# A change to a kernel

A Trainium2 kernel in raw Bass. Each change is traced through the code before it is run; then its result is given, and at the end why.

## The inputs

The reference program's inputs, by name, type and shape:

~~~text
x: float32 [384, 1024]
src: int32 [6528]
dst: int32 [6528]
edge_type_5: int32 [6528]
L0_gnn_edge_type_weights: float32 [4]
L0_gnn_wq: float32 [1024, 1024]
L0_gnn_bq: float32 [1024]
L0_gnn_wk: float32 [1024, 1024]
L0_gnn_bk: float32 [1024]
L0_gnn_wv: float32 [1024, 1024]
L0_gnn_bv: float32 [1024]
L0_gnn_wiq: float32 [1024, 1024]
L0_gnn_biq: float32 [1024]
L0_gnn_wik: float32 [1024, 1024]
L0_gnn_bik: float32 [1024]
L0_gnn_wiv: float32 [1024, 1024]
L0_gnn_biv: float32 [1024]
L0_gnn_wo: float32 [1024, 1024]
L0_gnn_bo: float32 [1024]
~~~

## The kernel

This version passes the check below. Parts that the changes do not touch are left out, as marked.

~~~python
from contextlib import ExitStack
import numpy as np
import concourse.bass as bass
from concourse import mybir
F32 = mybir.dt.float32
F32R = mybir.dt.float32r
F16 = mybir.dt.float16
BF16 = mybir.dt.bfloat16
I32 = mybir.dt.int32
ALU = mybir.AluOpType
ACT = mybir.ActivationFunctionType
P = 128
N = 384
F = 1024
H = 16
D = F // H
NT = N // P
KT = F // P
PAIRS = H // 2
E = 6528
ET = E // P
EG = 4
GROUPS = -(-ET // EG)
DST_ROW = 64
NW = 3 + 3 + 1
SLABS = NW * KT
HALF = 512
GS = F // HALF
KS = KT // GS
RAW = 3
RING = 4
AHEAD = RING - 1
EPS = 1e-5
LOW = -3.0e38
SCALE = 1.0 / float(np.sqrt(D))
UNWRITTEN = -1.0
assert SCALE == 0.125 and H * D == F and ET * P == E
V0, VV0, Q0, K0, QK0, O0 = 0, KT, 2 * KT, 3 * KT, 4 * KT, 6 * KT
BQ, BK, BV, BIQ, BIK, BIV = (n * KT for n in range(6))
WARM = [18, 4, 0, 2]
TILES_AHEAD = 3
UNITS_FROM = 2
CHAIN = (NT + ET) // 2
LATE = CHAIN - NT
UNIT_ORDER = [6, 0, 7, 1, 8, 2, 9, 3, 10, 4, 11, 5, 12]
assert 2 * CHAIN == NT + ET and LATE == 6 * EG and sorted(UNIT_ORDER) == list(range(GROUPS))
LO_ALL = QK0 + TILES_AHEAD + 3
def tiles_of(group):
    return range(group * EG, min((group + 1) * EG, ET))
def gat_kernel(nc, slabs, x, edge_cols, edge_rows, edge_weights, biases, bo, out):
    with ExitStack() as ctx:
        def sb(name, shape, dt):
            return ctx.enter_context(nc.sbuf_tensor(name, shape, dt))
        def sem(name):
            return ctx.enter_context(nc.semaphore(name))
        x_sb = sb("x_sb", [P, NT, F], F32)
        a_hi = sb("a_hi", [P, KT, N], F32R)
        a_lo = sb("a_lo", [P, KT, N], F32R)
        b_hi = sb("b_hi", [P, KT, N], F32R)
        b_lo = sb("b_lo", [P, KT, N], F32R)
        c_hi = sb("c_hi", [P, KT, N], F32R)
        c_lo = sb("c_lo", [P, KT, N], F32R)
        v2 = sb("v2", [P, NT, PAIRS, 4, D], F32R)
        raw = sb("raw", [P, RAW, F], F32)
        w_hi = sb("w_hi", [P, RING, F], F32R)
        w_lo = sb("w_lo", [P, RING, F], F32R)
        q2_hi = sb("q2_hi", [P, 2, N], F32R)
# ... lines 68 to 94 left out
        above = sb("above", [P, P], F16)
        ident = sb("ident", [P, P], F32)
        ew = sb("ew", [P, 4], F32)
        sp = sb("sp", [P, 5, 4], F32)
# ... lines 99 to 106 left out
        row_inv = sb("row_inv", [P, 2, 2 * NT], F32)
        y = x_sb
        mask = work[:, 0:NT * N].rearrange("p (t n) -> p t n", n=N)
        half_sum = work[:, NT * N:(NT + 1) * N]
        bo_sb = work2[:, 0:F]
        head_out = work2[:, NT * N:(NT + 1) * N]
        probs = [[prob[:, 0], prob[:, 1]],
                 [prob[:, 2], work2[:, 0:NT * N].rearrange("p (t n) -> p t n", n=N)]]
        mask_late = prob[:, 1]
        mask_part = prob[:, 0]
        cells = [nc.dram_tensor(f"cells{c}", (N * N + P, 1), F32) for c in range(2)]
        key_rows = nc.dram_tensor("key_rows", (1, E), F32)
        def key_copy(pos):
            first, n = [(work2, 0), (work2, 4), (work2, 8), (work, 0), (work, 4), (work, 8), (prob, 19), (prob, 23),
                        (prob, 3), (prob, 7), (prob, 11), (prob, 15), (prob, 0)][pos], len(tiles_of(UNIT_ORDER[pos])) * P
            flat = prob[:, :, :, :].rearrange("p a t n -> p (a t n)") if first[0] is prob else first[0]
            return flat[:, first[1] * P:first[1] * P + n]
        def cell_rows(c):
            return cells[c][0:N * N, :].rearrange("(t p n) a -> p t (n a)", p=P, n=N)
        banks = ctx.enter_context(nc.psum_tensor("banks", [P, 8, HALF], F32))
        bank = [banks[:, i, :] for i in range(8)]
        h_bank = [bank[4], bank[7], bank[3], bank[5], bank[0], bank[1], bank[2], bank[4]]
        tile_bank = bank[6:8]
        v2_bank = [bank[3:6], bank[0:3]]
        pair_bank = bank[6]
        head_bank = bank[7]
        cut = HALF + HALF // 2
        out_pieces = [(0, n, slice(0, HALF), bank[b][:, :]) for n, b in enumerate((6, 3, 4))]
        out_pieces += [(1, n, slice(HALF, F), bank[b][:, :]) for n, b in enumerate((5, 0))]
        out_pieces += [(1, 2, slice(HALF, cut), bank[1][:, 0:cut - HALF]), (1, 2, slice(cut, F), bank[2][:, 0:F - cut])]
        edges_in, rows_in, small_in, y_in = sem("edges_in"), sem("rows_in"), sem("small_in"), sem("y_in")
        ew_in = sem("ew_in")
        x_in = [[sem(f"x_in{t}_{b}") for b in range(2)] for t in range(NT)]
        slab_in = [sem(f"slab_in{r}") for r in range(RAW)]
        const_step, iota_ok, above_ok = sem("const_step"), sem("iota_ok"), sem("above_ok")
        dump_ok, ident_ok, fill_ok = sem("dump_ok"), sem("ident_ok"), sem("fill_ok")
        edge_step, rows_ok, key_row_ok, keys_out, later_ok, value_ok = (
            sem("edge_step"), sem("rows_ok"), sem("key_row_ok"), sem("keys_out"), sem("later_ok"), sem("value_ok"))
        keys_in = [sem(f"keys_in{i}") for i in range(GROUPS)]
        value_step, live_ok, cell_ok = sem("value_step"), sem("live_ok"), sem("cell_ok")
        filled = sem("filled")
        scattered = [sem(f"scattered{c}") for c in range(2)]
        mask_in = sem("mask_in")
        sp_step, sp_in, sp_exp, sp_ln, sp_ok = sem("sp_step"), sem("sp_in"), sem("sp_exp"), sem("sp_ln"), sem("sp_ok")
        mask_step, mask_ok = sem("mask_step"), sem("mask_ok")
        stats_step, stats_agg, var_ok, rstd_ok, shift_ok, h_ok = (
            sem("stats_step"), sem("stats_agg"), sem("var_ok"), sem("rstd_ok"), sem("shift_ok"), sem("h_ok"))
        h_step, h_last_ok = sem("h_step"), sem("h_last_ok")
        h_turned, h_hi, h_lo = sem("h_turned"), sem("h_hi"), sem("h_lo")
        half_hi, half_lo, early_hi = sem("half_hi"), sem("half_lo"), sem("early_hi")
        slab_hi, slab_lo, slab_lo_dve, slab_used = sem("slab_hi"), sem("slab_lo"), sem("slab_lo_dve"), sem("slab_used")
        tile_hi, tile_lo = sem("tile_hi"), sem("tile_lo")
        v2_done, v2_hi, v2_lo = sem("v2_done"), sem("v2_hi"), sem("v2_lo")
        score_done, masked = sem("score_done"), sem("masked")
        exp_done, inv_ok, prob_ok = sem("exp_done"), sem("inv_ok"), sem("prob_ok")
        pt_done, pt_done_high = sem("pt_done"), sem("pt_done_high")
        pt_hi_ok, pt_lo_ok = sem("pt_hi_ok"), sem("pt_lo_ok")
        head_done, half_ok, head_sum, head_hi, head_lo = (
            sem("head_done"), sem("half_ok"), sem("head_sum"), sem("head_hi"), sem("head_lo"))
        y_ok, out_done, out_ok, stored = sem("y_ok"), sem("out_done"), sem("out_ok"), sem("stored")
        def score_bank(c):
            return bank[c]
        def in_halves(h):
            return h < H - 4
        def pt_place(h, m):
            if not in_halves(h):
                return bank[m][:, 0:N]
            own = slice(h % 2 * NT * D, (h % 2 + 1) * NT * D)
            return banks[:, 2 * m:2 * m + 2, own].rearrange("p x (n d) -> p x n d", d=D)
        def pt_as_placed(pt, h, m):
            return pt[:, m, :].rearrange("p (n x d) -> p x n d", x=2, d=D) if in_halves(h) else pt[:, m, :]
        block = ctx.enter_context(nc.Block())
        def tile_place(t):
            stage, j = t // KT, t % KT
            if stage < 3:
                hi, lo, b = [(b_hi, b_lo, BV), (b_hi, b_lo, BQ), (c_hi, c_lo, BK)][stage]
                return hi[:, j, :], lo[:, j, :], b + j, tile_bank[t % 2]
            pair = (t - 3 * KT) // 2
            hi, lo, b = [(q2_hi, q2_lo, BIQ), (k2_hi, k2_lo, BIK)][t % 2]
            return hi[:, pair % 2, :], lo[:, pair % 2, :], b + pair, bank[7] if t - 3 * KT in (1, 3, 5) else pair_bank
        def split_place(s):
            j = s - O0 - KS
            if j < 0:
                return w_hi[:, s % RING, :], w_lo[:, s % RING, :]
            hi, lo = (b_hi, b_lo) if j < 3 else (c_hi, c_lo)
            part = slice(j % 3 * F, (j % 3 + 1) * F)
            return tuple(a[:, :, :].rearrange("p k n -> p (k n)")[:, part] for a in (hi, lo))
        def wait_split_place(eng, s):
            if s >= O0 + KS:
                eng.wait_ge(slab_used, O0)
            elif s >= RING:
                eng.wait_ge(slab_used, s - RING + 1)
        def lo_by_vector(s):
            return 2 <= s < LO_ALL
        def lo_count(s):
            return sum(lo_by_vector(r) == lo_by_vector(s) for r in range(s + 1))
        def wait_lo(eng, s):
            eng.wait_ge(slab_lo_dve if lo_by_vector(s) else slab_lo, lo_count(s))
        def slabs_of_step(j):
            return [range(38 + 2 * j, 39 + 2 * j), range(39 + 2 * j, 40 + 2 * j)] if j < PAIRS - 2 else [
                range(50 + 3 * (j - 6), 51 + 3 * (j - 6)), range(51 + 3 * (j - 6), 53 + 3 * (j - 6))]
        def chunk_at(j, n, x):
            return 6 * j + 2 * n + x
        def slab_of(t):
            return t if t < KT else t + KT
        def rows_of(h):
            own = (h % 2) * D
            return slice(own, own + D), slice(D - own, 2 * D - own)
# ... lines 215 to 217 left out
        def _(sp_eng):
            for t in range(NT):
                sp_eng.dma_start(x_sb[:, t, 0:HALF], x[t * P:(t + 1) * P, 0:HALF]).then_inc(x_in[t][0], 16)
            def load_keys(pos):
                unit = UNIT_ORDER[pos]
                part = key_rows[0:1, unit * EG * P:(unit * EG + len(tiles_of(unit))) * P]
                sp_eng.dma_start(key_copy(pos), part.to_broadcast([P, len(tiles_of(unit)) * P])).then_inc(
                    keys_in[pos], 16)
            for s in range(SLABS):
                if s >= RAW:
                    wait_lo(sp_eng, s - RAW)
                    if s == RAW:
                        sp_eng.wait_ge(half_lo, 1)
                if s == 0:
                    sp_eng.wait_ge(x_in[0][0], 16)
                sp_eng.dma_start(raw[:, s % RAW, :], slabs[s]).then_inc(slab_in[s % RAW], 16)
                if s == 1:
                    sp_eng.dma_start(ew[:], edge_weights.rearrange("(a n) -> a n", a=1).to_broadcast([P, 4])).then_inc(
# ... lines 236 to 257 left out
                if s == Q0 + 2:
                    sp_eng.wait_ge(h_turned, KT)
                    sp_eng.wait_ge(later_ok, 3 * EG)
                    for t in range(NT):
# ... lines 262 to 266 left out
            sp_eng.wait_ge(stored, 16 * len(out_pieces))
        @block.gpsimd
        def _(pool):
            nc.gpsimd.iota(iota[:], pattern=[[1, N]], base=0, channel_multiplier=0,
                           allow_small_or_imprecise_dtypes=True).then_inc(iota_ok, 1)
            nc.gpsimd.memset(above[:], 1.0).then_inc(const_step, 1)
            nc.gpsimd.memset(ident[:], 0.0).then_inc(const_step, 1)
            nc.gpsimd.memset(minus_half[:], -0.5).then_inc(const_step, 1)
            nc.gpsimd.iota(dump[:], pattern=[[0, ET]], base=N * N, channel_multiplier=1,
                           allow_small_or_imprecise_dtypes=True).then_inc(dump_ok, 1)
            for t in range(NT):
                nc.gpsimd.iota(self_cell[:, t:t + 1], pattern=[[0, 1]], base=t * P * (N + 1),
                               channel_multiplier=N + 1).then_inc(dump_ok, 1)
            pool.wait_ge(const_step, 3)
            nc.gpsimd.affine_select(out=above[:], in_=above[:], compare_op=ALU.is_gt, fill=0.0,
                                    base=0, pattern=[[1, P]], channel_multiplier=-1).then_inc(above_ok, 1)
            nc.gpsimd.affine_select(out=ident[:], in_=ident[:], compare_op=ALU.not_equal, fill=1.0,
                                    base=0, pattern=[[-1, P]], channel_multiplier=1).then_inc(ident_ok, 1)
            for c in range(2):
                nc.gpsimd.memset(prob[:, c], (LOW, UNWRITTEN)[c]).then_inc(fill_ok, 1)
            for t in range(NT):
                pool.wait_ge(var_ok, t + 1)
                nc.gpsimd.tensor_tensor(rstd[:, t:t + 1], var_eps[:, t:t + 1], minus_half[:, 0:1],
                                        ALU.pow).then_inc(rstd_ok, 1)
            def split_lo(s):
                pool.wait_ge(slab_hi, s)
                hi, lo = split_place(s)
                nc.gpsimd.tensor_tensor(lo, raw[:, s % RAW, :], hi.bitcast(F32), ALU.subtract).then_inc(slab_lo, 1)
            def pair_lo_part(pair):
                pool.wait_ge(head_hi, pair + 1)
                nc.gpsimd.tensor_tensor(a_lo[:, pair, :], head_out, a_hi[:, pair, :].bitcast(F32),
                                        ALU.subtract).then_inc(head_lo, 1)
            pool.wait_ge(early_hi, 1)
            nc.gpsimd.tensor_tensor(w_lo[:, 0, HALF:F], raw[:, 0, HALF:F], w_hi[:, 0, HALF:F].bitcast(F32),
                                    ALU.subtract).then_inc(slab_lo, 1)
            def scatter(i, c):
                if i == 0:
                    pool.wait_ge(filled, 32)
                    pool.wait_ge(sp_ok, 1)
                    pool.wait_ge(dump_ok, 1 + NT)
                else:
                    pool.wait_ge(scattered[c], 16 * i)
                if c == 0 and i < NT:
                    nc.gpsimd.indirect_dma_start(
                        out=cells[0][:, :], out_offset=bass.IndirectOffsetOnAxis(ap=self_cell[:, i:i + 1], axis=0),
                        in_=sp[:, 1, 3:4], in_offset=None).then_inc(scattered[0], 16)
                    return
                t = i - NT if c == 0 else LATE + i
                pool.wait_ge(value_ok, 1)
                pool.wait_ge(cell_ok, UNIT_ORDER.index(t // EG) + 1)
                nc.gpsimd.indirect_dma_start(
                    out=cells[c][:, :], out_offset=bass.IndirectOffsetOnAxis(ap=cell[:, t:t + 1], axis=0),
                    in_=value[:, t:t + 1], in_offset=None).then_inc(scattered[c], 16)
            split_lo(1)
            pool.wait_ge(rows_in, 32)
            nc.gpsimd.tensor_copy(rows[:], rows_i[:]).then_inc(rows_ok, 1)
            pool.wait_ge(rows_ok, 1)
            nc.gpsimd.tensor_scalar(key_row[:], rows[:, 0, :], float(N), 0.0, ALU.mult, ALU.add).then_inc(rows_ok, 1)
            pool.wait_ge(rows_ok, 2)
            nc.gpsimd.tensor_tensor(key_row[:], key_row[:], rows[:, 1, :], ALU.add).then_inc(key_row_ok, 1)
            done = 0
            while done < 2 * CHAIN:
# ... lines 329 to 333 left out
            def norm_part(j, n):
                for x in range(2):
                    c = 2 * n + x
                    pool.wait_ge(inv_ok, chunk_at(j, n, x) + 1)
                    nc.gpsimd.tensor_scalar(probs[j % 2][x][:, n, :], probs[j % 2][x][:, n, :],
                                            row_inv[:, j % 2, c:c + 1], 1.0, ALU.mult, ALU.mult).then_inc(prob_ok, 1)
# ... lines 340 to 357 left out
        def _(act):
            def split_hi(s):
                act.wait_ge(slab_in[s % RAW], 16 * (s // RAW + 1))
                wait_split_place(act, s)
                nc.scalar.activation(split_place(s)[0], raw[:, s % RAW, :], ACT.Copy).then_inc(slab_hi, 1)
            def tile_hi_part(t):
                hi, _, b, psum = tile_place(t)
                act.wait_ge(slab_used, slab_of(t) + 1)
                nc.scalar.activation(hi, psum[:, 0:N], ACT.Identity, bias=bias[:, b:b + 1]).then_inc(tile_hi, 1)
            def first_slab_hi():
                half = slice(0, HALF)
                act.wait_ge(slab_in[0], 16)
                nc.scalar.activation(w_hi[:, 0, half], raw[:, 0, half], ACT.Copy).then_inc(half_hi, 1)
            def scale_last(part):
                nc.scalar.activation(x_sb[:, NT - 1, part], x_sb[:, NT - 1, part], ACT.Copy,
                                     scale=rstd[:, NT - 1:NT]).then_inc(h_ok, 1)
            for t in range(NT):
                act.dma_start(x_sb[:, t, HALF:F], x[t * P:(t + 1) * P, HALF:F]).then_inc(x_in[t][1], 16)
            for t in range(NT):
                if t == NT - 1:
                    first_slab_hi()
                if t < NT - 1:
                    act.wait_ge(shift_ok, t + 1)
                    nc.scalar.activation(x_sb[:, t, :], x_sb[:, t, :], ACT.Relu, scale=rstd[:, t:t + 1],
                                         bias=shift[:, t:t + 1]).then_inc(h_ok, 1)
                else:
                    act.wait_ge(h_step, 1)
                    act.wait_ge(rstd_ok, NT)
                    for part in (slice(0, P), slice(P, 2 * P)):
                        scale_last(part)
            for k in range(KT):
                act.wait_ge(h_turned, k + 1)
                nc.scalar.activation(a_hi[:, k, :], h_bank[k][:, 0:N], ACT.Copy).then_inc(h_hi, 1)
                if k == 0:
                    scale_last(slice(2 * P, HALF))
                if k == KT // 2 - 1:
                    split_hi(1)
            for s in range(2, AHEAD):
                split_hi(s)
            act.wait_ge(sp_in, 1)
            nc.scalar.activation(sp[:, 2, :], sp[:, 1, :], ACT.Exp).then_inc(sp_exp, 1)
            act.wait_ge(small_in, 16)
            for s in range(QK0 + TILES_AHEAD):
                if s < 2:
                    tile_hi_part(s)
                split_hi(s + AHEAD)
                if s < VV0:
                    if s >= 2:
                        tile_hi_part(s)
                    if s == 0:
                        act.wait_ge(sp_exp, 1)
                        nc.scalar.activation(sp[:, 3, :], sp[:, 2, :], ACT.Ln, bias=1.0).then_inc(sp_ln, 1)
                    if s == 2:
                        act.wait_ge(sp_ln, 1)
                        nc.scalar.activation(sp[:, 2, 0:3], minus_half[:], ACT.Exp).then_inc(sp_exp, 1)
                elif s < Q0:
                    g, k = (s - VV0) // KS, (s - VV0) % KS
                    if k == KS - 1:
                        for t in range(NT):
                            if t < NT - 1:
                                act.wait_ge(v2_done, g * (NT - 1) + t + 1)
                            else:
                                act.wait_ge(slab_used, s + 1)
                            pairs = PAIRS // GS
                            nc.scalar.activation(
                                v2[:, t, g * pairs:(g + 1) * pairs, 0:4:3, :],
                                v2_bank[g][t][:, :].rearrange("p (a b d) -> p a b d", b=2, d=D),
                                ACT.Copy).then_inc(v2_hi, 1)
                else:
                    tile_hi_part(s - KT)
            def pair_hi_part(pair):
                act.wait_ge(head_sum, 2 * pair + 2)
                nc.scalar.activation(a_hi[:, pair, :], head_out, ACT.Copy).then_inc(head_hi, 1)
            def exp_part(j, n):
                for x in range(2):
                    c = 2 * n + x
                    act.wait_ge(masked, chunk_at(j, n, x) + 1)
                    nc.scalar.activation(probs[j % 2][x][:, n, :], probs[j % 2][x][:, n, :], ACT.Exp, scale=-1.0,
                                         bias=neg_max[:, j % 2, c:c + 1],
                                         accum_out=row_sum[:, j % 2, c:c + 1]).then_inc(exp_done, 1)
            def pt_hi_part(h, m):
                if in_halves(h):
                    both = h // 2 * 2 * NT + 2 * (m + 1)
                    act.wait_ge(pt_done, both)
                    act.wait_ge(pt_done_high, both)
                else:
                    act.wait_ge(pt_done, h * NT + m + 1)
                if h >= 1:
                    act.wait_ge(head_done, h)
                nc.scalar.activation(pt_as_placed(pt_hi, h, m), pt_place(h, m), ACT.Copy).then_inc(pt_hi_ok, 1)
            def half_part(h):
                own, other = rows_of(h)
                act.wait_ge(head_done, h + 1)
                b = BIV + h // 2
                nc.scalar.activation(half_sum[own, :], head_bank[other, 0:N], ACT.Identity,
                                     bias=bias[own, b:b + 1]).then_inc(half_ok, 1)
# ... lines 454 to 493 left out
        def _(dve):
            def edge_keys():
                dve.wait_ge(edges_in, 16)
                nc.vector.tensor_copy(cols[:], cols_i[:, 0:2, :]).then_inc(edge_step, 1)
                nc.vector.tensor_scalar(type3[:], cols_i[:, 2, :], 3, None, ALU.add).then_inc(edge_step, 1)
                dve.wait_ge(edge_step, 2)
                nc.vector.scalar_tensor_tensor(key[:], cols[:, 0, :], float(N), cols[:, 1, :],
                                               op0=ALU.mult, op1=ALU.add).then_inc(edge_step, 1)
                nc.vector.tensor_scalar(cls_e[:], type3[:], 3, None, ALU.bitwise_and).then_inc(edge_step, 1)
                dve.wait_ge(dump_ok, 1)
                dve.wait_ge(edge_step, 4)
                nc.vector.tensor_tensor(key_dump[:], key[:], dump[:], ALU.subtract).then_inc(edge_step, 1)
            def edge_sign():
                dve.wait_ge(ew_in, 16)
                nc.vector.tensor_scalar(sp[:, 0, :], ew[:], -1.0, None, ALU.mult).then_inc(sp_step, 1)
                nc.vector.tensor_scalar(sp[:, 4, :], ew[:], 0.0, None, ALU.max).then_inc(sp_step, 1)
                dve.wait_ge(sp_step, 1)
                nc.vector.tensor_tensor(sp[:, 1, :], sp[:, 0, :], ew[:], ALU.min).then_inc(sp_in, 1)
            def shift_part(t):
                dve.wait_ge(rstd_ok, t + 1)
                nc.vector.scalar_tensor_tensor(shift[:, t:t + 1], mean_var[:, t, 0:1], -1.0, rstd[:, t:t + 1],
                                               op0=ALU.mult, op1=ALU.mult).then_inc(shift_ok, 1)
            def edge_unit_later(pos):
                tiles = tiles_of(UNIT_ORDER[pos])
                dve.wait_ge(keys_in[pos], 16)
                dve.wait_ge(above_ok, 1)
                for i, t in enumerate(tiles):
                    turn = pos * EG + i
                    if turn >= 2:
                        dve.wait_ge(later_ok, turn - 1)
                    nc.vector.scalar_tensor_tensor(
                        junk[:, turn % 2, :], key_copy(pos)[:, i * P:(i + 1) * P], key[:, t:t + 1], above[:],
                        op0=ALU.is_equal, op1=ALU.mult, accum_out=later[:, t:t + 1]).then_inc(later_ok, 1)
            def edge_unit_cells(pos):
                tiles = tiles_of(UNIT_ORDER[pos])
                a, b = tiles[0], tiles[-1] + 1
                dve.wait_ge(later_ok, min(pos * EG + EG, ET))
                nc.vector.scalar_tensor_tensor(live[:, a:b], later[:, a:b], 0.0, key_dump[:, a:b],
                                               op0=ALU.is_equal, op1=ALU.mult).then_inc(live_ok, 1)
                dve.wait_ge(live_ok, pos + 1)
                nc.vector.tensor_tensor(cell[:, a:b], live[:, a:b], dump[:, a:b], ALU.add).then_inc(cell_ok, 1)
            def edge_unit(pos):
                edge_unit_later(pos)
                edge_unit_cells(pos)
            def edge_values():
# ... lines 539 to 546 left out
                for c in range(1, 4):
                    last, into = value_part[:, (c - 1) % 2, :], value if c == 3 else value_part[:, c % 2, :]
                    dve.wait_ge(value_step, 2 * c - 1)
                    nc.vector.tensor_scalar(live[:], cls_e[:], float(c), sp[:, 1, c:c + 1], ALU.is_equal,
                                            ALU.mult).then_inc(value_step, 1)
                    dve.wait_ge(value_step, 2 * c)
                    nc.vector.tensor_tensor(into[:, :], live[:], last, ALU.add).then_inc(
                        value_step if c < 3 else value_ok, 1)
                dve.wait_ge(value_ok, 1)
            for t in range(NT):
                for b in range(2):
                    dve.wait_ge(x_in[t][b], 16)
                    nc.vector.bn_stats(stats[:, t, b, :], x_sb[:, t, b * HALF:(b + 1) * HALF]).then_inc(stats_step, 1)
                    if t >= 1 and b == 0:
                        shift_part(t - 1)
                dve.wait_ge(stats_step, 2 * (t + 1))
                nc.vector.bn_aggr(mean_var[:, t, :], stats[:, t, :, :]).then_inc(stats_agg, 1)
                dve.wait_ge(stats_agg, t + 1)
                nc.vector.tensor_scalar(var_eps[:, t:t + 1], mean_var[:, t, 1:2], EPS, None, ALU.add).then_inc(var_ok, 1)
            for b in range(2):
                h_last = x_sb[:, NT - 1, b * HALF:(b + 1) * HALF]
                if b == 1:
                    dve.wait_ge(rstd_ok, NT)
                nc.vector.tensor_scalar(h_last, h_last, mean_var[:, NT - 1, 0:1], 0.0, ALU.subtract,
                                        ALU.max).then_inc(h_step, 1)
            dve.wait_ge(h_step, 2)
            nc.vector.tensor_scalar(h_last, h_last, rstd[:, NT - 1:NT], None, ALU.mult).then_inc(h_last_ok, 1)
            dve.wait_ge(half_hi, 1)
            nc.vector.tensor_tensor(w_lo[:, 0, 0:HALF], raw[:, 0, 0:HALF], w_hi[:, 0, 0:HALF].bitcast(F32),
                                    ALU.subtract).then_inc(half_lo, 1)
            dve.wait_ge(slab_in[0], 16)
            nc.vector.tensor_copy(w_hi[:, 0, HALF:F], raw[:, 0, HALF:F]).then_inc(early_hi, 1)
            def tile_lo_part(t):
                hi, lo, b, psum = tile_place(t)
                dve.wait_ge(tile_hi, t + 1)
                nc.vector.scalar_tensor_tensor(lo, psum[:, 0:N], bias[:, b:b + 1], hi.bitcast(F32),
                                               op0=ALU.add, op1=ALU.subtract).then_inc(tile_lo, 1)
            def pair_lo_part(pair):
                dve.wait_ge(head_hi, pair + 1)
                nc.vector.tensor_tensor(a_lo[:, pair, :], head_out, a_hi[:, pair, :].bitcast(F32),
                                        ALU.subtract).then_inc(head_lo, 1)
            def split_lo(s):
                dve.wait_ge(slab_hi, s)
                hi, lo = split_place(s)
                nc.vector.tensor_tensor(lo, raw[:, s % RAW, :], hi.bitcast(F32), ALU.subtract).then_inc(slab_lo_dve, 1)
            def build_mask():
                dve.wait_ge(mask_in, 32)
                nc.vector.scalar_tensor_tensor(mask_part, mask_late, 0.0, mask, op0=ALU.is_lt,
                                               op1=ALU.mult).then_inc(mask_step, 1)
                dve.wait_ge(mask_step, 1)
                nc.vector.scalar_tensor_tensor(mask, mask_late, 0.0, mask_part, op0=ALU.max,
                                               op1=ALU.add).then_inc(mask_ok, 1)
            for k in range(KT):
                dve.wait_ge(h_hi, k + 1)
                nc.vector.tensor_tensor(a_lo[:, k, :], h_bank[k][:, 0:N], a_hi[:, k, :].bitcast(F32),
                                        ALU.subtract).then_inc(h_lo, 1)
            edge_sign()
            for s in range(2, AHEAD):
                split_lo(s)
            for s in range(QK0 + TILES_AHEAD):
                if s < 2:
                    tile_lo_part(s)
                if lo_by_vector(s + AHEAD):
                    split_lo(s + AHEAD)
                if s < VV0:
                    if s >= 2:
                        tile_lo_part(s)
                    if s == 0:
                        edge_keys()
                        edge_values()
                    if s >= UNITS_FROM:
                        edge_unit(s - UNITS_FROM)
                elif s < Q0:
# ... lines 620 to 622 left out
                    if k == KS - 1:
                        for t in range(NT):
                            dve.wait_ge(v2_hi, g * NT + t + 1)
                            pairs = slice(g * PAIRS // GS, (g + 1) * PAIRS // GS)
                            nc.vector.tensor_tensor(
                                v2[:, t, pairs, 1:3, :], v2_bank[g][t][:, :].rearrange("p (a b d) -> p a b d", b=2, d=D),
                                v2[:, t, pairs, 0:4:3, :].bitcast(F32), ALU.subtract).then_inc(v2_lo, 1)
                else:
                    tile_lo_part(s - KT)
                    if s == QK0:
                        build_mask()
            def max_part(j, n):
                for x in range(2):
                    c, at = 2 * n + x, chunk_at(j, n, x)
                    dve.wait_ge(score_done, at + 1)
                    if at == 0:
                        dve.wait_ge(mask_ok, 1)
                    if at == 6:
                        dve.wait_ge(y_ok, NT)
                    nc.vector.tensor_tensor_reduce(
                        out=probs[j % 2][x][:, n, :], in0=score_bank(c)[:, 0:N], in1=mask[:, n, :], scale=-SCALE,
                        scalar=3.4e38, op0=ALU.add, op1=ALU.min,
                        accum_out=neg_max[:, j % 2, c:c + 1]).then_inc(masked, 1)
            def inv_part(j, n):
                for x in range(2):
                    c = 2 * n + x
                    dve.wait_ge(exp_done, chunk_at(j, n, x) + 1)
                    nc.vector.reciprocal(row_inv[:, j % 2, c:c + 1], row_sum[:, j % 2, c:c + 1]).then_inc(inv_ok, 1)
            def pt_lo_part(h, m):
                dve.wait_ge(pt_hi_ok, h * NT + m + 1)
                nc.vector.tensor_tensor(pt_as_placed(pt_lo, h, m), pt_place(h, m),
                                        pt_as_placed(pt_hi, h, m).bitcast(F32), ALU.subtract).then_inc(pt_lo_ok, 1)
            def head_part(h):
                own, _ = rows_of(h)
                dve.wait_ge(half_ok, h + 1)
                if h >= 2:
                    dve.wait_ge(head_lo, h // 2)
                nc.vector.tensor_tensor(head_out[own, :], head_bank[own, 0:N], half_sum[own, :],
                                        ALU.add).then_inc(head_sum, 1)
            def y_part(t):
                dve.wait_ge(y_in, 16 * (NT + 1))
                nc.vector.tensor_tensor(y[:, t, :], y[:, t, :], bo_sb, ALU.add).then_inc(y_ok, 1)
            for j in range(PAIRS + 1):
# ... lines 666 to 689 left out
                if in_halves(h):
# ... lines 691 to 694 left out
                    if j < PAIRS - 2:
                        tile_lo_part(3 * KT + 4 + 2 * j)
                else:
                    head_part(h)
                    if j < PAIRS:
# ... lines 700 to 703 left out
            pair_lo_part(PAIRS - 1)
            dve.wait_ge(y_ok, NT)
            for i, (_, n, cols_out, psum) in enumerate(out_pieces):
                dve.wait_ge(out_done, i + 1)
                nc.vector.tensor_tensor(y[:, n, cols_out], psum, y[:, n, cols_out], ALU.add).then_inc(out_ok, 1)
        @block.tensor
        def _(pe):
            def products(psum, w, a, first, last):
                nc.tensor.matmul(psum, w[0], a[0], start=first, stop=False)
                nc.tensor.matmul(psum, w[1], a[0], start=False, stop=False)
                return nc.tensor.matmul(psum, w[0], a[1], start=False, stop=last)
            def split_slab(s):
                wait_lo(pe, s)
                return split_place(s)
            def tile(t, a_h, a_l, ks=range(KT)):
                hi, lo = split_slab(slab_of(t))
                if t > 3 * KT + 6:
                    pe.wait_ge(tile_lo, t)
                elif t >= 2:
                    pe.wait_ge(tile_lo, t - 1)
                psum = tile_place(t)[3]
                for k in ks:
                    c = slice(k * P, (k + 1) * P)
                    mm = products(psum[:, 0:N], (hi[:, c], lo[:, c]), (a_h[:, k, :], a_l[:, k, :]), k == 0,
                                  k == KT - 1)
                if k == KT - 1:
                    mm.then_inc(slab_used, 1)
            def moving(s, base, a_h, a_l, banks, done):
                hi, lo = split_slab(s)
                g, part = (s - base) // KS, (s - base) % KS
                for n in range(NT):
                    m = slice(n * P, (n + 1) * P)
                    for b in range(GS):
                        k, c = part * GS + b, slice(b * HALF, (b + 1) * HALF)
                        mm = products(banks[g][n][:, :], (a_h[:, k, m], a_l[:, k, m]), (hi[:, c], lo[:, c]),
                                      k == 0, k == KT - 1)
                    if n == NT - 1:
                        mm.then_inc(slab_used, 1)
                    elif part == KS - 1:
                        mm.then_inc(done, 1)
            def warm(n):
                for _ in range(n):
                    nc.tensor.matmul(tile_bank[0][:, 0:N], above[:], iota[:], start=True, stop=True)
            def turn_h(k, t):
                mm = nc.tensor.transpose(h_bank[k][:, t * P:(t + 1) * P], x_sb[:, t, k * P:(k + 1) * P], ident[:])
                if t == NT - 1:
                    mm.then_inc(h_turned, 1)
            pe.wait_ge(iota_ok, 1)
            pe.wait_ge(above_ok, 1)
            warm(WARM[0])
            pe.wait_ge(ident_ok, 1)
            for t in range(NT - 1):
                pe.wait_ge(h_ok, t + 1)
                for k in range(KT - 1):
                    turn_h(k, t)
                warm(WARM[t + 1])
            for k in range(2):
                pe.wait_ge(h_ok, NT + k)
                turn_h(k, NT - 1)
            warm(WARM[NT])
            def first_tile():
                hi, lo = split_place(0)
                psum = tile_place(0)[3]
                pe.wait_ge(half_hi, 1)
                for k in range(KT):
                    c = slice(k * P, (k + 1) * P)
                    if k == KT // 2:
                        wait_lo(pe, 0)
                    pe.wait_ge(h_hi, k + 1)
                    nc.tensor.matmul(psum[:, 0:N], hi[:, c], a_hi[:, k, :], start=(k == 0), stop=False)
                    if k == 0:
                        pe.wait_ge(h_ok, NT + 2)
                        for late in range(2, KT // 2):
                            turn_h(late, NT - 1)
                        pe.wait_ge(half_lo, 1)
                    nc.tensor.matmul(psum[:, 0:N], lo[:, c], a_hi[:, k, :], start=False, stop=False)
                    if k == 0:
                        pe.wait_ge(h_last_ok, 1)
                        for late in range(KT // 2, KT - 1):
                            turn_h(late, NT - 1)
                    pe.wait_ge(h_lo, k + 1)
                    mm = nc.tensor.matmul(psum[:, 0:N], hi[:, c], a_lo[:, k, :], start=False, stop=(k == KT - 1))
                    if k == 0:
                        for t in range(NT):
                            turn_h(KT - 1, t)
                mm.then_inc(slab_used, 1)
            first_tile()
            for t in range(KT):
                if t >= 1:
                    tile(t, a_hi, a_lo)
            for s in range(VV0, Q0):
                if s - VV0 < KS:
                    pe.wait_ge(tile_lo, (s - VV0 + 1) * GS)
                moving(s, VV0, b_hi, b_lo, v2_bank, v2_done)
            for t in range(KT, 3 * KT):
                tile(t, a_hi, a_lo)
            def pair_tile(t, ks=range(KT)):
                if t % 2 == 0:
                    tile(t, b_hi, b_lo, ks)
                else:
                    tile(t, c_hi, c_lo, ks)
            def scores(j, n):
                turn, m = j % 2, slice(n * P, (n + 1) * P)
                if j >= 2:
                    pe.wait_ge(pt_lo_ok, (2 * j - 3) * NT + n + 1)
# ... lines 809 to 812 left out
                for p, (q, k) in enumerate(((q2_hi, k2_hi), (q2_hi, k2_lo), (q2_lo, k2_hi))):
                    for x in range(2):
                        own, _ = rows_of(x)
                        mm = nc.tensor.matmul(score_bank(2 * n + x)[:, 0:N], q[own, turn, m], k[own, turn, :],
                                              start=(p == 0), stop=(p == 2))
                        if p == 2:
                            mm.then_inc(score_done, 1)
            def turn_pair(pair):
                pe.wait_ge(prob_ok, chunk_at(pair, NT - 1, 1) + 1)
                for m in range(NT):
                    pe.wait_ge(masked, chunk_at(pair + 1, m, 1) + 1)
                    for x in range(2):
                        for n in range(NT):
                            for high in range(2):
# ... lines 827 to 830 left out
                                if n == NT - 1:
                                    mm.then_inc((pt_done, pt_done_high)[high], 1)
            def turn_probs(h):
                pe.wait_ge(prob_ok, chunk_at(h // 2, NT - 1, h % 2) + 1)
                j = h // 2 + 1
                for m in range(NT):
                    if j < PAIRS:
                        pe.wait_ge(masked, chunk_at(j, m // 2, m % 2) + 1)
                    for n in range(NT):
                        mm = nc.tensor.transpose(pt_place(h, m)[:, n * P:(n + 1) * P],
                                                 probs[h // 2 % 2][h % 2][:, n, m * P:(m + 1) * P], ident[:])
                    mm.then_inc(pt_done, 1)
            def heads_values(h):
                pair = h // 2
                if h >= 1:
                    pe.wait_ge(head_sum, h)
                else:
                    pe.wait_ge(tile_lo, 3 * KT + 6)
                for m in range(NT):
                    pe.wait_ge(pt_lo_ok, h * NT + m + 1)
                    w = v2[:, m, pair, 2 * (h % 2):2 * (h % 2) + 2, :]
                    nc.tensor.matmul(head_bank[:, 0:N], w, pt_hi[:, m, :], start=(m == 0), stop=False)
                    mm = nc.tensor.matmul(head_bank[:, 0:N], w, pt_lo[:, m, :], start=False, stop=(m == NT - 1))
                mm.then_inc(head_done, 1)
            def out_part(piece, ks):
                g, n, cols_out, psum = out_pieces[piece]
# ... lines 857 to 865 left out
                if k == KT - 1:
                    mm.then_inc(out_done, 1)
            pe.wait_ge(v2_lo, GS * NT)
            for t in range(TILES_AHEAD):
# ... lines 870 to 925 left out
def kernel(x, src, dst, edge_type_5, L0_gnn_edge_type_weights, L0_gnn_wq, L0_gnn_bq, L0_gnn_wk, L0_gnn_bk,
# ... lines 927 to 930 left out
    def stay(w):
        return np.asarray(w).reshape(KT, P, KT, P).transpose(0, 3, 2, 1).reshape(KT, P, F)
    def move(w):
        return np.asarray(w).reshape(GS, HALF, KS, GS, P).transpose(0, 2, 4, 3, 1).reshape(KT, P, F)
# ... lines 935 to 949 left out
    args = [nc.dram_tensor(name, a.shape, mybir.dt.from_np(a.dtype), kind="ExternalInput").ap()
            for name, a in arrays.items()]
    out = nc.dram_tensor("out_y", (N, F), F32, kind="ExternalOutput").ap()
# ... lines 953 to 955 left out
~~~

## The check

Each version is built for the chip and then run in the instruction-level simulator with its race detector on. The run must end, and the outputs must be finite and agree with the reference within bounds. A version can fail by a data race, a semaphore race, a deadlock, NaN or inf, wrong values, a read of memory that it has not written, or a refusal by the build. The simulator fills memory that was never written with NaN and refuses most reads of bytes that still belong to an earlier tile.

## Change 1, to the kernel above

~~~diff
--- before.py
+++ after.py
@@ -37,7 +37,7 @@
 assert SCALE == 0.125 and H * D == F and ET * P == E
 V0, VV0, Q0, K0, QK0, O0 = 0, KT, 2 * KT, 3 * KT, 4 * KT, 6 * KT
 BQ, BK, BV, BIQ, BIK, BIV = (n * KT for n in range(6))
-WARM = [18, 4, 0, 2]
+WARM = [20, 5, 0, 1]
 TILES_AHEAD = 3
 UNITS_FROM = 2
 CHAIN = (NT + ET) // 2
@@ -125,7 +125,7 @@
             return cells[c][0:N * N, :].rearrange("(t p n) a -> p t (n a)", p=P, n=N)
         banks = ctx.enter_context(nc.psum_tensor("banks", [P, 8, HALF], F32))
         bank = [banks[:, i, :] for i in range(8)]
-        h_bank = [bank[4], bank[7], bank[3], bank[5], bank[0], bank[1], bank[2], bank[4]]
+        h_bank = [bank[4], bank[7], bank[3], bank[5], bank[0], bank[1], bank[2]]
         tile_bank = bank[6:8]
         v2_bank = [bank[3:6], bank[0:3]]
         pair_bank = bank[6]
@@ -153,7 +153,7 @@
             sem("stats_step"), sem("stats_agg"), sem("var_ok"), sem("rstd_ok"), sem("shift_ok"), sem("h_ok"))
         h_step, h_last_ok = sem("h_step"), sem("h_last_ok")
         h_turned, h_hi, h_lo = sem("h_turned"), sem("h_hi"), sem("h_lo")
-        half_hi, half_lo, early_hi = sem("half_hi"), sem("half_lo"), sem("early_hi")
+        half_hi, half_lo, early_hi, second_lo = sem("half_hi"), sem("half_lo"), sem("early_hi"), sem("second_lo")
         slab_hi, slab_lo, slab_lo_dve, slab_used = sem("slab_hi"), sem("slab_lo"), sem("slab_lo_dve"), sem("slab_used")
         tile_hi, tile_lo = sem("tile_hi"), sem("tile_lo")
         v2_done, v2_hi, v2_lo = sem("v2_done"), sem("v2_hi"), sem("v2_lo")
@@ -164,6 +164,12 @@
         head_done, half_ok, head_sum, head_hi, head_lo = (
             sem("head_done"), sem("half_ok"), sem("head_sum"), sem("head_hi"), sem("head_lo"))
         y_ok, out_done, out_ok, stored = sem("y_ok"), sem("out_done"), sem("out_ok"), sem("stored")
+        def h_turned_at(k, t):
+            return h_bank[k][:, t * P:(t + 1) * P] if k < KT - 1 else bank[t][:, N:N + P]
+        def h_all(k):
+            return h_bank[k][:, 0:N] if k < KT - 1 else banks[:, 0:NT, N:N + P]
+        def as_turned(a, k):
+            return a[:, k, :] if k < KT - 1 else a[:, k, :].rearrange("p (t m) -> p t m", m=P)
         def score_bank(c):
             return bank[c]
         def in_halves(h):
@@ -291,6 +297,12 @@
             def split_lo(s):
                 pool.wait_ge(slab_hi, s)
                 hi, lo = split_place(s)
+                if s == 1:
+                    nc.gpsimd.tensor_tensor(lo[:, 0:HALF], raw[:, s, 0:HALF], hi[:, 0:HALF].bitcast(F32),
+                                            ALU.subtract).then_inc(second_lo, 1)
+                    nc.gpsimd.tensor_tensor(lo[:, HALF:F], raw[:, s, HALF:F], hi[:, HALF:F].bitcast(F32),
+                                            ALU.subtract).then_inc(slab_lo, 1)
+                    return
                 nc.gpsimd.tensor_tensor(lo, raw[:, s % RAW, :], hi.bitcast(F32), ALU.subtract).then_inc(slab_lo, 1)
             def pair_lo_part(pair):
                 pool.wait_ge(head_hi, pair + 1)
@@ -386,8 +398,8 @@
                     for part in (slice(0, P), slice(P, 2 * P)):
                         scale_last(part)
             for k in range(KT):
-                act.wait_ge(h_turned, k + 1)
-                nc.scalar.activation(a_hi[:, k, :], h_bank[k][:, 0:N], ACT.Copy).then_inc(h_hi, 1)
+                act.wait_ge(h_turned, min(k + 1, KT) if k < 2 else min(k + 1 + KT // 2, KT))
+                nc.scalar.activation(as_turned(a_hi, k), h_all(k), ACT.Copy).then_inc(h_hi, 1)
                 if k == 0:
                     scale_last(slice(2 * P, HALF))
                 if k == KT // 2 - 1:
@@ -574,8 +586,6 @@
             dve.wait_ge(half_hi, 1)
             nc.vector.tensor_tensor(w_lo[:, 0, 0:HALF], raw[:, 0, 0:HALF], w_hi[:, 0, 0:HALF].bitcast(F32),
                                     ALU.subtract).then_inc(half_lo, 1)
-            dve.wait_ge(slab_in[0], 16)
-            nc.vector.tensor_copy(w_hi[:, 0, HALF:F], raw[:, 0, HALF:F]).then_inc(early_hi, 1)
             def tile_lo_part(t):
                 hi, lo, b, psum = tile_place(t)
                 dve.wait_ge(tile_hi, t + 1)
@@ -598,8 +608,11 @@
                                                op1=ALU.add).then_inc(mask_ok, 1)
             for k in range(KT):
                 dve.wait_ge(h_hi, k + 1)
-                nc.vector.tensor_tensor(a_lo[:, k, :], h_bank[k][:, 0:N], a_hi[:, k, :].bitcast(F32),
+                nc.vector.tensor_tensor(as_turned(a_lo, k), h_all(k), as_turned(a_hi, k).bitcast(F32),
                                         ALU.subtract).then_inc(h_lo, 1)
+                if k == 0:
+                    dve.wait_ge(slab_in[0], 16)
+                    nc.vector.tensor_copy(w_hi[:, 0, HALF:F], raw[:, 0, HALF:F]).then_inc(early_hi, 1)
             edge_sign()
             for s in range(2, AHEAD):
                 split_lo(s)
@@ -716,7 +729,11 @@
                 wait_lo(pe, s)
                 return split_place(s)
             def tile(t, a_h, a_l, ks=range(KT)):
-                hi, lo = split_slab(slab_of(t))
+                if t == 1:
+                    hi, lo = split_place(t)
+                    pe.wait_ge(second_lo, 1)
+                else:
+                    hi, lo = split_slab(slab_of(t))
                 if t > 3 * KT + 6:
                     pe.wait_ge(tile_lo, t)
                 elif t >= 2:
@@ -724,6 +741,8 @@
                 psum = tile_place(t)[3]
                 for k in ks:
                     c = slice(k * P, (k + 1) * P)
+                    if t == 1 and k == KT // 2:
+                        wait_lo(pe, t)
                     mm = products(psum[:, 0:N], (hi[:, c], lo[:, c]), (a_h[:, k, :], a_l[:, k, :]), k == 0,
                                   k == KT - 1)
                 if k == KT - 1:
@@ -745,7 +764,7 @@
                 for _ in range(n):
                     nc.tensor.matmul(tile_bank[0][:, 0:N], above[:], iota[:], start=True, stop=True)
             def turn_h(k, t):
-                mm = nc.tensor.transpose(h_bank[k][:, t * P:(t + 1) * P], x_sb[:, t, k * P:(k + 1) * P], ident[:])
+                mm = nc.tensor.transpose(h_turned_at(k, t), x_sb[:, t, k * P:(k + 1) * P], ident[:])
                 if t == NT - 1:
                     mm.then_inc(h_turned, 1)
             pe.wait_ge(iota_ok, 1)
@@ -754,38 +773,45 @@
             pe.wait_ge(ident_ok, 1)
             for t in range(NT - 1):
                 pe.wait_ge(h_ok, t + 1)
-                for k in range(KT - 1):
+                for k in range(KT):
                     turn_h(k, t)
                 warm(WARM[t + 1])
             for k in range(2):
                 pe.wait_ge(h_ok, NT + k)
                 turn_h(k, NT - 1)
             warm(WARM[NT])
+            def turn_late():
+                pe.wait_ge(h_last_ok, 1)
+                for k in range(KT // 2, KT):
+                    turn_h(k, NT - 1)
             def first_tile():
                 hi, lo = split_place(0)
                 psum = tile_place(0)[3]
+                def first_product(k, w, a, stop=False):
+                    return nc.tensor.matmul(psum[:, 0:N], w[:, k * P:(k + 1) * P], a[:, k, :], start=False, stop=stop)
+                turn_late()
                 pe.wait_ge(half_hi, 1)
-                for k in range(KT):
-                    c = slice(k * P, (k + 1) * P)
+                pe.wait_ge(h_hi, 1)
+                nc.tensor.matmul(psum[:, 0:N], hi[:, 0:P], a_hi[:, 0, :], start=True, stop=False)
+                pe.wait_ge(h_ok, NT + 2)
+                for k in range(2, KT // 2):
+                    turn_h(k, NT - 1)
+                pe.wait_ge(half_lo, 1)
+                first_product(0, lo, a_hi)
+                pe.wait_ge(h_hi, 2)
+                first_product(1, hi, a_hi)
+                first_product(1, lo, a_hi)
+                for k in range(2):
+                    pe.wait_ge(h_lo, k + 1)
+                    first_product(k, hi, a_lo)
+                for k in range(2, KT):
                     if k == KT // 2:
                         wait_lo(pe, 0)
                     pe.wait_ge(h_hi, k + 1)
-                    nc.tensor.matmul(psum[:, 0:N], hi[:, c], a_hi[:, k, :], start=(k == 0), stop=False)
-                    if k == 0:
-                        pe.wait_ge(h_ok, NT + 2)
-                        for late in range(2, KT // 2):
-                            turn_h(late, NT - 1)
-                        pe.wait_ge(half_lo, 1)
-                    nc.tensor.matmul(psum[:, 0:N], lo[:, c], a_hi[:, k, :], start=False, stop=False)
-                    if k == 0:
-                        pe.wait_ge(h_last_ok, 1)
-                        for late in range(KT // 2, KT - 1):
-                            turn_h(late, NT - 1)
+                    first_product(k, hi, a_hi)
+                    first_product(k, lo, a_hi)
                     pe.wait_ge(h_lo, k + 1)
-                    mm = nc.tensor.matmul(psum[:, 0:N], hi[:, c], a_lo[:, k, :], start=False, stop=(k == KT - 1))
-                    if k == 0:
-                        for t in range(NT):
-                            turn_h(KT - 1, t)
+                    mm = first_product(k, hi, a_lo, stop=(k == KT - 1))
                 mm.then_inc(slab_used, 1)
             first_tile()
             for t in range(KT):
~~~

### Trace

1. Hunks in order.
- `WARM` becomes `[20, 5, 0, 1]`: the number of throwaway matmuls into bank 6.
- `h_bank` loses its eighth entry (bank 4).
- New semaphore `second_lo`.
- New helpers `h_turned_at`, `h_all`, `as_turned`: k = 7 lives in columns 384:512 of banks 0, 1, 2.
- Pool `split_lo(1)` becomes two halves, incrementing `second_lo` and then `slab_lo`.
- ACT's `h_turned` thresholds change, and its copy uses the helpers.
- The DVE copy of `w_hi[:, 0, HALF:F]` moves behind k = 0 of the `a_lo` loop.
- DVE's `a_lo` subtraction uses the helpers.
- PE `tile(1)` waits `second_lo`, then `wait_lo` at k = 4.
- `turn_h` targets `h_turned_at`, and the early rounds cover all eight k.
- `turn_late` is new, and `first_tile` is reordered.

2. `WARM`: are all indices valid? They are `WARM[0]`, `WARM[1]`, `WARM[2]` and `WARM[NT]` = `WARM[3]`. Bank 6 is unread until tile 0, whose first matmul has `start=True`. No leftover sum survives.

3. Where do the transposes land? k = 0..6 use banks 4, 7, 3, 5, 0, 1, 2, columns 0:384. k = 7, t = 0, 1, 2 uses banks 0, 1, 2, columns 384:512. Columns are disjoint, and 384+128 = 512 fits the bank. Every block is fp32 and is written once. The Trainium skill says `first_mm` clears bits and not data over a bank, and no accumulation group is open in banks 0..5 here, so a shared bank loses nothing. The accumulating bank is 6.

4. Does each ACT threshold match the new order? `h_turned` increments only at t = 2. PE order is k = 0, 1, then `turn_late` 4, 5, 6, 7, then 2, 3. The counts are k0:1, k1:2, k4:3, k5:4, k6:5, k7:6, k2:7, k3:8. ACT waits 1, 2, then min(2+1+4, 8) = 7 for k = 2, 8 for k = 3, and 8 for k = 4..7. Each covers its own block. The t = 0, 1 transposes precede on PE, whose matmuls complete in program order per the Trainium skill.

5. Are the transposed inputs ready? `turn_late` reads `x_sb[:, 2, 512:1024]`, behind `pe.wait_ge(h_last_ok, 1)`. DVE increments that after `h_step` 2 and the final multiply. k = 2, 3 read columns 256:512, behind `h_ok >= NT + 2` = 5. ACT's increments are 1, 2 for t = 0, 1, then 3, 4 for the two parts, and 5 after the k = 0 copy. The early k = 7 transposes use x_sb t = 0, 1, which `h_ok` 1 and 2 cover.

6. Is there a cycle? PE's `turn_late` needs only DVE, which has not yet waited on PE. PE then waits `half_hi` (ACT, earlier) and `h_hi` 1, met from `h_turned` 1. ACT then does the third scaling, so PE passes 5 and turns k = 2, 3. ACT k = 2 waits 7, which needs only those. `half_lo` follows `half_hi` on DVE. `h_lo` 1 needs `h_hi` 1. DVE then waits `slab_in[0]`, which has no PE dependence, and copies; Pool's `early_hi` wait is met. Pool has already produced all three `rstd_ok`. ACT's `split_hi(1)` follows its k = 3 copy, then Pool's `split_lo(1)` runs. PE waits `wait_lo(0)` at k = 4, which is `slab_lo` 1. The chain closes with no loop.

7. Is the moved copy guarded? PE reads `hi[:, 512:]` of slab 0 first at k = 4, after `slab_lo` 1. Pool issues that increment after `early_hi`. SP reloads raw slot 0 at s = 3 after `slab_lo` 1 and `half_lo` 1, so both halves have been read. DVE's `slab_in[0] >= 16` cannot be met by slab 3's increments, because slab 3 is issued only after this copy.

8. Are the products complete? k = 0 and 1 get hi·a_hi, lo·a_hi and, in the `for k in range(2)` loop, hi·a_lo. k = 2..7 get all three. That is 24 matmuls in bank 6, the first with start and the last with stop. `lo[:, 0:512]` is covered by `half_lo`, and later columns by `wait_lo(pe, 0)`. Each `a_lo` has its `h_lo` wait.

9. `split_lo(1)`: is the count still right? `lo_count(1)` = 2: the slab 0 upper half gives 1, the new second half gives 2. PE `tile(1)` reads columns 0:512 at k = 0..3 after `second_lo` 1, which also implies `slab_hi` 1. At k = 4 it waits 2. SP overwrites raw slot 1 at s = 4 after `slab_lo` 2. Does that cover the first half's read? The Pool queue is strict FIFO, and completion of the second instruction needs all eight cores, each of which has finished its share of the first. Nothing here makes Pool read another core's output. Slices are same-sized [128, 512] in SBUF, legal for Pool.

10. Shapes: `banks[:, 0:NT, N:N + P]` is [128, 3, 128], and `as_turned(a, 7)` is [128, 3, 128] over a 384-element row. Partitions stay in dim 0. ACT and DVE already read several banks in `pt_place`. All 384 elements of `a_hi[:, 7]` and `a_lo[:, 7]` are written.

11. PE writes against readers: while ACT or DVE reads bank 4 or 7, PE writes other banks: 7 (while only bank 4 is read), 6, 0, 1, 2, then 3 and 5. While ACT reads bank 3 (k = 2), PE writes 5 or 6. Tile 1 enters bank 7 only after `h_lo` 8. `v2_bank[0]` and `[1]` follow that too. No PE write shares a bank with an unordered reader.

12. ACT against DVE in one bank? ACT's k = 7 copy reads banks 0, 1, 2 and waits only for `h_turned` 8. DVE's k = 6 subtraction reads bank 2 once `h_hi` is 7, and k = 4, 5 could lag in banks 0, 1. No wait separates them, so both engines may read bank 2 together. The Trainium skill's PSUM page counts read against read as a collision on the chip. The bytes are disjoint (0:384 against 384:512) and neither side writes, so no value depends on the order and it is no race over data. Whether the detector reports a pair of reads on one bank is not settled by the printed lines. This stays the open risk.

13. Later reuse: SP's guard at `Q0 + 2` is `h_turned >= KT`. Count 8 still means every transpose is done, because k = 3 is last and PE completes in order. One more semaphore stays below the 256 on the core, of which some are reserved.

14. Weighing: counts, products, slab halves and waits all close, the `h_turned` renumbering by `min(k + 1 + KT // 2, KT)`. The riskiest new access is ACT's read of `banks[:, 0:NT, N:N + P]` beside DVE's k = 6 read of bank 2. Its data is closed by `h_turned` 8, but its bank sharing is not ordered. Since only reads meet there, the forecast is a pass, with a bank conflict report as the main alternative.

Verdict before the run: it passes the check (chance of passing: 66 in 100).

### Result

The version failed with a data race.

~~~text
PsumBankConflict: PSUM bank conflict (core 0): DVE READ(banks) and the earlier Activation READ(banks) both use PSUM bank 0, partitions 0-31, and nothing orders them: the earlier instruction is Activation instruction #18 and engine DVE is only synchronized with Activation instructions through #15.
Prior Instruction I-750 : ACT Activation wait:S[h_turned]>=8 out=[dt.float32r@a_hi_set+2688:[[3072, 128], [1, 384]]] in=[dt.float32@banks_set+384:[[4096, 128], [512, 3], [1, 128]], 0, 1, 0] func=ActivationFunctionType.Copy  update:S[h_hi]++1
Current Instruction I-1379 : DVE TensorTensor wait:S[h_hi]>=5 out=[dt.float32r@a_lo_set+1536:[[3072, 128], [1, 384]]] in=[dt.float32@banks_set:[[4096, 128], [1, 384]], dt.float32@a_hi_set+1536:[[3072, 128], [1, 384]]] op=AluOpType.subtract  update:S[h_lo]++1
~~~

## Trying a fix

Step 12 already found this fault. The message names ACT's k = 7 copy (offset 2688 = 7·384, `h_turned` >= 8) against DVE's k = 4 read of bank 0 (`h_hi` >= 5). The copy needs `h_lo` at 7, which also covers banks 1 and 2.

~~~diff
--- before.py
+++ after.py
@@ -400,4 +400,6 @@
             for k in range(KT):
                 act.wait_ge(h_turned, min(k + 1, KT) if k < 2 else min(k + 1 + KT // 2, KT))
+                if k == KT - 1:
+                    act.wait_ge(h_lo, KT - 1)
                 nc.scalar.activation(as_turned(a_hi, k), h_all(k), ACT.Copy).then_inc(h_hi, 1)
                 if k == 0:
~~~

`h_lo` 7 follows DVE's k = 4, 5 and 6 reads, so ACT's k = 7 copy meets no open read in banks 0, 1 or 2. Those DVE steps need at most `h_hi` 7, which ACT gives before the new wait, and `slab_in[0]`, so no loop appears. The remaining k use distinct banks. The main risk is a hidden second fault in the split of slab 1 or in reordered PE accesses. Chance of passing: 88 in 100.

The patched version passed the check.

The run confirms that the added wait clears the reported conflict and that no other shows in the simulator; the patched version was not run on a chip. The patch cures the fault: `h_lo` 7 puts DVE's k = 4, 5 and 6 reads before ACT's k = 7 copy. It gives up the overlap of those reads with that copy. Making DVE's k = 4 subtraction wait for `h_hi` 8 would also order them.

## Why change 1 failed

Two engines in one PSUM bank and quadrant must be ordered, reads included, whatever the columns: so the message and the Trainium skill's PSUM page. Before the change k = 7 shared a bank only with k = 0, and PE turned it after `pe.wait_ge(h_lo, k + 1)`. A chip is exposed to harm: ScalarE and VectorE reads measured colliding gave an error status and mostly wrong read data. This version was not run on a chip.

The trace in hindsight. Step 12 found the unordered sharing and then let it go: "The bytes are disjoint (0:384 against 384:512) and neither side writes, so no value depends on the order and it is no race over data." It treated a bank conflict as a matter of bytes, although that same step cited the page that counts read against read. The absent order was visible in the printed lines: `min(k + 1 + KT // 2, KT)` is 8 from k = 3 on, so it holds nothing back at k = 7.

Step 12 put k = 6 and bank 2 first, and mentioned the pair that was reported only as a possible lag.

Step 11's finding on PE writes holds, but it says nothing of ACT against DVE. Step 4 renumbered `h_turned` for the new order of PE without asking what the old count of 8 had implied about DVE.

Step 14 named the access as the riskiest and its bank sharing as unordered, yet forecast a pass "Since only reads meet there", which repeats the false step.

To carry over. When a change moves PSUM data into spare columns of banks that another engine reads, check every ACT and DVE pair by bank and quadrant, reads against reads included, and require that waits, direct or through other engines, order each pair that shares both. When a producer's increments are reordered, check which orderings its old wait carried implicitly.
